# A change to a kernel

A Trainium2 kernel in raw Bass. Each change is traced through the code before it is run; then its result is given, and at the end why.

## The inputs

From the reference program:

~~~python
kernel_name = 'mk_decoder_preln_d1_seqx_r4_f1fa40'
~~~

The reference program's inputs, by name, type and shape:

~~~text
x: float32 [8, 256, 512]
ctx_2048: float32 [8, 256, 512]
mask_Bx1x2048_fk1: float32 [8, 1, 512]
L0_attn_W_qkv: float32 [8192, 512]
L0_attn_W_z: float32 [4096, 512]
L0_attn_W_b: float32 [32, 512]
L0_attn_W_a: float32 [32, 512]
L0_attn_conv_w: float32 [8192, 1, 4]
L0_attn_dt_bias: float32 [32]
L0_attn_A_log: float32 [32]
L0_attn_norm_w: float32 [128]
L0_attn_W_out: float32 [512, 4096]
L0_xattn_Wq: float32 [256, 256]
L0_xattn_bq: float32 [256]
L0_xattn_Wk: float32 [256, 256]
L0_xattn_bk: float32 [256]
L0_xattn_Wv: float32 [256, 256]
L0_xattn_bv: float32 [256]
L0_ffn_W1: float32 [2048, 512]
L0_ffn_W2: float32 [512, 2048]
L0_ffn_W3: float32 [2048, 512]
~~~

## The kernel

This version passes the check below. Parts that the changes do not touch are left out, as marked.

~~~python
from contextlib import ExitStack
import numpy as np
import concourse.bass as bass
from concourse import mybir
F32 = mybir.dt.float32
F32R = mybir.dt.float32r
F16 = mybir.dt.float16
ALU = mybir.AluOpType
ACT = mybir.ActivationFunctionType
AX_X = mybir.AxisListType.X
P = 128
BATCH, SEQ, HID = 8, 256, 512
TILES = BATCH * SEQ // P
TOK = BATCH * SEQ
KT = HID // P
HK, PV, TAPS = 16, 2, 4
NV = HK * PV
# ... lines 18 to 24 left out
LOG_EXP = "natural_log_exp_and_others"
# ... lines 26 to 39 left out
        self.sem, self.n = sem, per_round
# ... lines 41 to 51 left out
class Memory:
    def __init__(self, nc, ctx):
        self.nc, self.ctx = nc, ctx
    def sb(self, name, shape, dt=F32):
        return self.ctx.enter_context(self.nc.sbuf_tensor(name, shape, dt))
    def ps(self, name, shape=(P, 512), dt=F32):
        return self.ctx.enter_context(self.nc.psum_tensor(name, list(shape), dt))
    def sem(self, name):
        return self.nc.alloc_semaphore(name)
    def event(self, name, per_round=1):
        return Event(self.sem(name), per_round)
def layernorm_transposed(nc, tag, x_all, cols, xh, xl, prefetch=None):
    with ExitStack() as ctx:
        m = Memory(nc, ctx)
        stats = m.sb(tag + "stats", [P, TILES, 6])
        mv = m.sb(tag + "mv", [P, TILES, 2])
        rstd = m.sb(tag + "rstd", [P, TILES])
        lnv = m.sb(tag + "lnv", [P, TILES])
        xn = [m.sb(f"{tag}xn{i}", [P, HID]) for i in range(4)]
        bank = [m.ps(f"{tag}bank{i}") for i in range(4)]
        stats_done = m.sem(tag + "stats_done")
        mv_done = m.sem(tag + "mv_done")
        lnv_done = m.sem(tag + "lnv_done")
        rstd_done = m.sem(tag + "rstd_done")
# ... lines 76 to 79 left out
        block = ctx.enter_context(nc.Block())
        if prefetch is not None:
            @block.sync
            def _(sp):
                prefetch(sp)
        @block.vector
        def _(dve):
            with dve.Fori(0, TILES) as i:
                dve.bn_stats(stats[:, bass.ds(i, 1), :].rearrange("p a b -> p (a b)"),
                             x_all[:, bass.ds(i, 1), :].rearrange("p a b -> p (a b)")).then_inc(stats_done, 1)
            dve.wait_ge(stats_done, TILES)
            for i in range(TILES):
                dve.bn_aggr(mv[:, i, :], stats[:, i, :]).then_inc(mv_done, 1)
            dve.wait_ge(rstd_done, 1)
            dve.wait_ge(mv_done, TILES)
# ... lines 95 to 102 left out
            def lower_parts(r):
                for u in range(4):
                    i = r * 4 + u
                    dve.wait_ge(hi_done, i + 1)
                    dve.tensor_tensor(xl[:, :, bass.ds(i * P, P)],
                                      bank[u][:, :].rearrange("p (k t) -> p k t", k=KT),
                                      xh[:, :, bass.ds(i * P, P)].bitcast(F32), ALU.subtract).then_inc(lo_done, 1)
# ... lines 110 to 115 left out
        def _(act):
            act.preload_act_table_set(LOG_EXP)
            act.wait_ge(mv_done, TILES)
            act.activation(lnv[:, :], mv[:, :, 1], ACT.Ln, bias=cols["ln_eps"]).then_inc(lnv_done, 1)
            act.wait_ge(lnv_done, 1)
            act.activation(rstd[:, :], lnv[:, :], ACT.Exp, scale=-0.5).then_inc(rstd_done, 1)
            for i in range(TILES):
                act.wait_ge(turned, i + 1)
                act.activation(xh[:, :, bass.ds(i * P, P)],
                               bank[i % 4][:, :].rearrange("p (k t) -> p k t", k=KT), ACT.Copy).then_inc(hi_done, 1)
        @block.tensor
        def _(pe):
            def four(r):
                for u in range(4):
                    i = r * 4 + u
                    pe.wait_ge(normed, i + 1)
                    if not isinstance(r, int):
                        pe.wait_ge(lo_done, i - 3)
                    for k in range(KT):
                        t = pe.transpose(bank[u][:, k * P:(k + 1) * P], xn[u][:, k * P:(k + 1) * P], cols["ident"])
                    t.then_inc(turned, 1)
            four(0)
            with pe.Fori(1, TILES // 4) as r:
                four(r)
def gates(nc, xh, xl, wab_d, gate_const, cols, beta, decay_rows):
    with ExitStack() as ctx:
# ... lines 142 to 149 left out
        sp = m.sb("gate_sp", [P, TILES, NV])
# ... lines 151 to 155 left out
        loaded, split, product, taken, turned, copied, step, astep = (m.sem(n) for n in (
# ... lines 157 to 159 left out
        block = ctx.enter_context(nc.Block())
        @block.sync
        def _(sync):
            sync.dma_start(w[:, :, :], wab_d).then_inc(loaded, 16)
            sync.wait_ge(rows_done, NSEC)
            sync.dma_start(decay_rows.rearrange("w h t -> h w t"), gt[0:NV, :].rearrange("h (w t) -> h w t", w=NSEC))\
                .then_inc(rows_out, 16)
            sync.wait_ge(rows_out, 16)
        @block.tensor
        def _(pe):
# ... lines 170 to 180 left out
            for i in range(TILES):
                pe.wait_ge(taken, i * P // WIN + 1)
                pe.transpose(bank[i // 8][:, (i % 8) * 2 * NV:(i % 8 + 1) * 2 * NV], gt[:, i * P:(i + 1) * P],
                             cols["ident"][0:2 * NV, 0:2 * NV]).then_inc(turned, 1)
# ... lines 185 to 191 left out
        def _(dve):
            dve.wait_ge(loaded, 16)
# ... lines 194 to 197 left out
            bias = gate_const[:, 0, :].unsqueeze(1).to_broadcast([P, TILES, NV])
            dve.tensor_tensor(u[:, :, :], g[:, :, NV:], bias, ALU.add).then_inc(step, 1)
# ... lines 200 to 214 left out
        def _(act):
            act.preload_act_table_set(LOG_EXP)
            for w in range(NSEC):
                act.wait_ge(product, w + 1)
                act.activation(gt[:, w * WIN:(w + 1) * WIN], wide[w % 2][0:2 * NV, :], ACT.Copy).then_inc(taken, 1)
            for j in range(2):
                act.wait_ge(turned, 8 * (j + 1))
                act.activation(g[:, j * 8:(j + 1) * 8, :], bank[j][:, :].rearrange("p (i h) -> p i h", i=8),
                               ACT.Copy).then_inc(copied, 1)
            act.wait_ge(copied, 2)
            act.activation(eb[:, :, :], g[:, :, 0:NV], ACT.Exp, scale=-1.0).then_inc(astep, 1)
            act.activation(ea[:, :], gate_const[:, 1, :], ACT.Exp).then_inc(astep, 1)
            act.wait_ge(step, 3)
            act.activation(sp[:, :, :], v[:, :, :], ACT.Exp).then_inc(astep, 1)
            act.wait_ge(astep, 3)
            act.activation(sp[:, :, :], sp[:, :, :], ACT.Ln, bias=cols["one"]).then_inc(astep, 1)
            for w in range(NSEC):
                act.wait_ge(rows_turned, (w + 1) * WIN // P)
                act.activation(gt[0:NV, w * WIN:(w + 1) * WIN], (wide + bank)[w][0:NV, :], ACT.Exp).then_inc(rows_done, 1)
def delta_net(nc, y_all, xh, xl, w_d, conv_w, cols, lmask, half_mask, beta, decay_rows):
    with ExitStack() as ctx:
# ... lines 236 to 295 left out
        ident, ident16, ones = cols["ident"], cols["ident16"], cols["ones"]
        block = ctx.enter_context(nc.Block())
# ... lines 298 to 303 left out
        def half(q):
# ... lines 305 to 333 left out
        def pe_norms(pe, t):
            E["ksq"].wait(pe, t, 0)
            E["bt"].wait_before(pe, t)
            pe.matmul(ms[0][:, :], ones, ksq[:, :], start=True, stop=True).then_inc(E["kssp"].sem, 1)
# ... lines 338 to 357 left out
        def pe_out_norms(pe, s, p, more):
# ... lines 359 to 361 left out
            pe.matmul(sum_bank[p][:, :], ones, osq[p][:, :], start=True, stop=True).then_inc(E["oss"].sem, 1)
# ... lines 363 to 501 left out
        def act_conv(act, t, j):
# ... lines 503 to 512 left out
            act.activation(cv[j][:, :], pj[j % 2][:, :], ACT.Copy,
                           scale=conv_t[:, j * TAPS + TAPS - 1:(j + 1) * TAPS])\
               .then_inc(E["c3"].sem, 1)
        def act_gate(act, s, p):
            E["pz"].wait(act, s, p)
            E["sz"].wait_before(act, s)
            act.activation(ez[p][:, :], pj[p][:, :], ACT.Exp, scale=-1.0).then_inc(E["ez"].sem, 1)
            E["g2"].wait_before(act, s)
            act.activation(sz[p][:, :], pj[p][:, :], ACT.Copy).then_inc(E["zc"].sem, 1)
        def act_sigmoid(act, s, p):
            E["e1"].wait(act, s, p)
            act.activation(ez[p][:, :], ez[p][:, :], ACT.Ln).then_inc(E["lz"].sem, 1)
            E["lz"].wait(act, s, p)
            act.activation(ez[p][:, :], ez[p][:, :], ACT.Exp, scale=-1.0).then_inc(E["rz"].sem, 1)
# ... lines 527 to 531 left out
        def act_norms(act, t):
            E["kss"].wait(act, t, 0)
            act.activation(krn[:, :], krn[:, :], ACT.Ln, scale=SS_SCALE).then_inc(E["kln"].sem, 1)
# ... lines 535 to 537 left out
        def act_out_norms(act, s, p):
# ... lines 539 to 542 left out
            act.activation(gat[p][:, :], gat[p][:, :], ACT.Exp, scale=-0.5).then_inc(E["ors"].sem, 1)
# ... lines 544 to 547 left out
        def act_round_gated(act, s, p):
            E["g2"].wait(act, s, p)
            act.activation(g_hi[p][:, :], gat[p][:, :], ACT.Copy).then_inc(E["ghi"].sem, 1)
        def act_section(act, s, bp, hk, prev, nxt, first, more):
            if prev:
                act_out_squares(act, s + -1)
            for c in range(2):
                E["vt"].wait(act, s, c)
                act.activation(v_t[:, c, :], pj[c][:, :], ACT.Copy).then_inc(E["vc"].sem, 1)
# ... lines 557 to 559 left out
            for c in range(2):
# ... lines 561 to 563 left out
                act.activation(t_i[c], tu_bank[c][:, :], ACT.Copy).then_inc(E["tc"].sem, 1)
            if nxt:
                act_conv(act, s + 1, KEY)
            for lv in range(1, LEVELS):
# ... lines 568 to 570 left out
                for c in range(2):
# ... lines 572 to 576 left out
                    else:
                        act.activation(u_f[:, c, :], tu_bank[c][:, :], ACT.Copy).then_inc(E["uc"].sem, 1)
# ... lines 579 to 583 left out
                if lv == 4:
                    E["vc"].wait(act, s, 0)
                    act.activation(v_r[:, :], v_t[:, 0, :], ACT.Copy).then_inc(E["vr"].sem, 1)
# ... lines 587 to 605 left out
            act.activation(d0[:, :], xp[0][:, :], ACT.Copy).then_inc(E["d0"].sem, 1)
# ... lines 607 to 615 left out
            act.activation(d0[:, :], xp[0][:, :], ACT.Copy).then_inc(E["d0"].sem, 1)
# ... lines 617 to 623 left out
        def act_weights(act, hk_w, j):
            w_loaded[j % RING].wait(act, hk_w, 16 * (j // RING) + 15)
            act.activation(piece(j)[0], w_raw[:, j % RING, :], ACT.Copy).then_inc(w_rounded.sem, 1)
        def dve_weights(dve, hk_w, j):
            w_rounded.wait(dve, hk_w, j)
            hi, lo = piece(j)
            dve.tensor_tensor(lo, w_raw[:, j % RING, :], hi.bitcast(F32), ALU.subtract).then_inc(w_split.sem, 1)
# ... lines 631 to 638 left out
        def act_beta(act, t, q):
# ... lines 640 to 642 left out
            for c in range(2):
                o = c * (SEQ + 1) + 1
                act.activation(beta_diag[:, slot(q), o:o + P], ident, ACT.Copy,
                               scale=beta_s[:, 2 * (q // PV) + c, q % PV:q % PV + 1]).then_inc(E["bd"].sem, 1)
# ... lines 647 to 705 left out
        def dve_table(dve, t, b, c, out, kq, done, after):
# ... lines 707 to 710 left out
            dve.tensor_tensor(out[:, b * PV:(b + 1) * PV, sl], dec[:, b:NM:2, sl.start + o:sl.stop + o],
                              kq_bank[kq][:, sl].unsqueeze(1).to_broadcast([P, PV, sl.stop - sl.start]), ALU.mult)\
               .then_inc(E[done].sem, 1)
# ... lines 714 to 725 left out
        def dve_inverse(dve, s):
            E["at"].wait(dve, s, 3)
            for c, sl in enumerate((slice(0, P), slice(SEQ, TRI))):
                dve.scalar_tensor_tensor(out=by_mat(a_n[:, c, :]), in0=a_t[:, :, sl], scalar=-1.0,
                                         in1=ident.unsqueeze(1).to_broadcast([P, NM, P]), op0=ALU.mult,
                                         op1=ALU.add).then_inc(E["an"].sem, 1)
            for c in range(2):
# ... lines 733 to 735 left out
                dve.tensor_tensor(by_mat(u_i[c]), by_mat(a_n[:, c, :]),
                                  lmask[:, :].unsqueeze(1).to_broadcast([P, NM, P]), ALU.mult)\
                   .then_inc(E["u0"].sem, 1)
        def dve_gated(dve, s):
            for p in range(PV):
                E["ors"].wait(dve, s, p)
                dve.scalar_tensor_tensor(out=gat[p][:, :], in0=xp[p][:, :], scalar=cols["norm_w"], in1=gat[p][:, :],
# ... lines 743 to 762 left out
        def dve_section(dve, s, bp, hk, prev, nxt, first, more):
# ... lines 764 to 773 left out
            for lv in range(1, LEVELS):
# ... lines 775 to 779 left out
                for c in range(2 if lv < WIDE else 0):
# ... lines 781 to 783 left out
                    keep = half_mask[:, lv - 1, :].rearrange("p (n i) -> p n i", i=1 << lv).unsqueeze(1)
                    dve.tensor_tensor(out, of, keep.to_broadcast([P, NM, P >> (lv + 1), 1 << lv]), ALU.mult)\
# ... lines 786 to 877 left out
        def load_decays(sp, hk, bp):
# ... lines 879 to 883 left out
            rows = decay_rows[bp, hk * PV:(hk + 1) * PV, :].rearrange("p (b t) -> (p b) t", b=2).unsqueeze(0)
            sp.dma_start(dec[:, :, 1:SEQ + 1], rows.to_broadcast([P, NM, SEQ])).then_inc(rows_in.sem, 16)
            sp.dma_start(dec[:, :, SEQ + 2:], rows[:, :, P:].to_broadcast([P, NM, P])).then_inc(rows_in.sem, 16)
        @block.sync
        def _(sp):
            load_weights(sp, 0, range(4))
            load_decays(sp, 0, 0)
            load_weights(sp, 0, range(4, PIECES))
            for hk in range(HK):
                for bp in range(1, NSEC):
                    load_decays(sp, hk, bp)
                if hk < HK - 1:
                    load_weights(sp, hk + 1, range(4))
                    load_decays(sp, hk + 1, 0)
                    load_weights(sp, hk + 1, range(4, PIECES))
# ... lines 899 to 901 left out
        @block.gpsimd
        def _(pool):
            for i in range(2):
                pool.memset(cin[i][:, :, 0:TAPS - 1], 0.0).then_inc(pads, 1)
            pool.memset(dec[:, :, 0:1], 0.0).then_inc(pads, 1)
            pool.memset(dec[:, :, SEQ + 1:SEQ + 2], 0.0).then_inc(pads, 1)
            pool.memset(beta_diag[:, :, :], 0.0).then_inc(pads, 1)
            for x in x_l[0] + x_l[1]:
                pool.tensor_copy(by_mat(x[:, :]), ident16.unsqueeze(1).to_broadcast([P, NM, P])).then_inc(ones_set, 1)
            for hk in range(HK):
                for bp in range(NSEC):
                    s = hk * NSEC + bp
                    for p in range(PV):
                        pool_silu(pool, s, p)
        @block.scalar
        def _(act):
            act.preload_act_table_set(LOG_EXP)
            run(act, act_prologue, act_section, act_epilogue)
        @block.tensor
        def _(pe):
            run(pe, pe_prologue, pe_section, pe_epilogue)
# ... lines 923 to 952 stand in the diff
UNITS = 2 * BATCH
NEG = 1e6
LEAD = 30
STEPS, SETS = 4 * HH, HH
R_MASK, R_MAX, K_ROWS = 4 * XD, P - 2, P
def cross_attention(nc, x_all, cols, a, down_parts):
    with ExitStack() as ctx:
# ... lines 960 to 966 stand in the diff
        sel = m.sb("sel", [4, 2])
        mcol = m.sb("mask_col", [P, BATCH, 4])
        tn = m.sb("target", [P, 2, HID])
        src = m.sb("source", [P, 2, HID])
# ... lines 971 to 981 left out
        qs = [m.sb(f"q_stack{i}", [K_ROWS, HH, HID], F32R) for i in range(2)]
        ks = [m.sb(f"k_stack{i}", [K_ROWS, HH, HID], F32R) for i in range(2)]
        vz = [m.sb(f"v_placed{i}", [P, 4, HH, 2 * XD]) for i in range(2)]
        half = m.sb("x_half", [P, 2])
# ... lines 986 to 993 left out
        rc = m.sb("recip_den", [P, 4, HH])
        rt = m.sb("recip_masked", [P, 4, HH, XD])
# ... lines 996 to 1004 left out
        E = {n: m.event("x_" + n, k) for n, k in dict(
            tn=2, src=32, mb=16, mr4=16, mbq=1, mval=2, mhi=2, mhs=2, mst=2,
            pq=1, pk=1, pv=1, full=2, hi=2, lo=2, vsb=1, vz=2, st0=16 * 10, st1=16 * 10,
            s1=STEPS, rm=STEPS, mt=4, mxh=4, mxl=4, mr0=64, mr1=64, sw=64, s2=STEPS, ex=STEPS,
            av=SETS, oc=2, dt=1, rc=1, rt=1, rx=1, mix=3, o=1, x=1, hw0=16, hw1=16, hp=1, hc=1, hb=8, hhi=1, hlo=1, hst=32).items()}
        loaded, zeroed, ones_in, blank, blank_odd = (m.sem("x_" + n) for n in ("loaded", "zeroed", "ones_in", "blank", "blank_odd"))
        block = ctx.enter_context(nc.Block())
        def is_first(u):
            return isinstance(u, int) and u == 0
        def batches(eng, start, unit):
            start(eng)
            for u in range(UNITS):
# ... lines 1017 to 1029 stand in the diff
                if not first:
                    E["pv"].wait(sp, b * 2 - 1, 0)
                    E["full"].wait(sp, b * 2 - 1, 1)
                sp.dma_start(src[:, :, :], a["ctx"][b]).then_inc(E["src"].sem, 32)
                sp.dma_start(mr4[:, :], a["mask"][b].to_broadcast([4, HID])).then_inc(E["mr4"].sem, 16)
            def load_mask(b):
                if b:
                    E["full"].wait(sp, b * 2 - 1, 1)
                sp.dma_start(mbp[:, :], a["mask"][b].to_broadcast([P, HID])).then_inc(E["mb"].sem, 16)
            def parts(u, f, side):
                E["hi"].wait(sp, u, side)
                sp.dma_start(parts_d[f, side, 0], qk_hi[side][:, :].bitcast(F32)).then_inc(E["sw"].sem, 16)
                E["lo"].wait(sp, u, side)
                sp.dma_start(parts_d[f, side, 1], qk_lo[side][:, :].bitcast(F32)).then_inc(E["sw"].sem, 16)
            def stack(u, f, e, before):
                if before is not None:
                    E["s2"].wait(sp, before, 16 * e + 15)
                elif u:
                    E["s1"].wait(sp, 0, 16 * e)
                E["sw"].wait(sp, u, 63)
                done = E["st0"] if e == 0 else E["st1"]
                for r in range(4):
                    for side, dst in ((0, qs[f]), (1, ks[f])):
                        part = (r >> 1) if side == 0 else (r & 1)
                        sp.dma_start(dst[r * XD:(r + 1) * XD, QD * e:QD * (e + 1), :].bitcast(F32),
                                     parts_d[f, side, part].rearrange("(j e d) t -> e d j t", e=2, d=XD)[e])\
                            .then_inc(done.sem, 16)
            def stack_masks(b, f, e):
                done = E["st0"] if e == 0 else E["st1"]
                E["mst"].wait(sp, b, 1)
                for side, dst in ((0, qs[f]), (1, ks[f])):
                    sp.dma_start(dst[R_MASK:R_MASK + 4, QD * e:QD * (e + 1), :].bitcast(F32),
                                 mst[:, side, :].bitcast(F32).unsqueeze(1).to_broadcast([4, QD, HID]))\
                        .then_inc(done.sem, 16)
            def load_down(u):
                if u > 1:
                    E["hp"].wait(sp, u - 2, 0)
                sp.dma_start(h_raw[u % 2][:, :], a["f_w2"][:, u, :]).then_inc(E[f"hw{u % 2}"].sem, 16)
            def store_down(u):
                E["hlo"].wait(sp, u, 0)
# ... lines 1070 to 1086 stand in the diff
                    load_down(u)
            start()
            for u in range(UNITS):
                b, f = u // 2, u % 2
                if u < UNITS - 1:
                    stack(u + 1, 1 - f, 1, u - 1 if u else None)
                    stack_masks((u + 1) // 2, 1 - f, 1)
                if u < UNITS - 2:
# ... lines 1095 to 1098 left out
                    stack(u + 2, f, 0, u)
                    stack_masks(b + 1, f, 0)
# ... lines 1101 to 1106 left out
        def pe_queries(pe, u, b, f):
# ... lines 1108 to 1112 left out
            for k in range(2):
                mm = pe.matmul(pb[:, :], wq[:, k, f * P:(f + 1) * P], tn[:, k, :], start=(k == 0), stop=(k == 1))
            mm.then_inc(E["pq"].sem, 1)
        def pe_keys(pe, u, b, f):
            E["full"].wait(pe, u, 0)
            E["src"].wait(pe, b, 31)
            for k in range(2):
                mm = pe.matmul(pb[:, :], wk[:, k, f * P:(f + 1) * P], src[:, k, :], start=(k == 0), stop=(k == 1))
# ... lines 1121 to 1127 stand in the diff
                E["vsb"].wait(pe, u + 1, 0)
            else:
                E["hc"].wait(pe, u - 1, 0)
            E[f"hw{f}"].wait(pe, b, 15)
            pe.matmul(pb[:, :], had[:, :], h_raw[f][:, :], start=True, stop=True).then_inc(E["hp"].sem, 1)
        def pe_source_values(pe, f, keys_before):
# ... lines 1134 to 1138 left out
            for st in range(4):
                for k in range(2):
                    mm = pe.matmul(pb[:, st * P:(st + 1) * P], src[:, k, st * P:(st + 1) * P],
                                   wv[:, k, f * P:(f + 1) * P], start=(st == 0 and k == 0),
                                   stop=(st == 3 and k == 1), skip_group_check=True)
            mm.then_inc(E["pv"].sem, 1)
        def pe_pass1(pe, u, f, n):
# ... lines 1146 to 1154 left out
            pe.matmul(s1[n % 2][:, :], qs[f][0:R_MAX, h, tt * P:(tt + 1) * P], ks[f][0:R_MAX, h, :],
                      start=True, stop=True).then_inc(E["s1"].sem, 1)
        def pe_turn_max(pe, u, g):
# ... lines 1158 to 1164 left out
            pe.transpose(turn[0:8, 0:P], mx[g % 2][:, :], cols["ident"]).then_inc(E["mt"].sem, 1)
        def pe_scores(pe, u, f, n):
# ... lines 1167 to 1174 left out
            pe.matmul(s2[n % 2][:, :], ks[f][:, h, st * P:(st + 1) * P], qs[f][:, h, :],
# ... lines 1176 to 1187 left out
        def pe_denominators(pe, u, t):
            if t == 0:
                E["oc"].wait(pe, u, 1)
            for e in range(2):
                c = 16 * (1 - e)
                mm = pe.matmul(turn[:, 2 * P + t * HH + e:2 * P + (t + 1) * HH:2], nb[e][:, t * P:(t + 1) * P],
                               cols["ident"][:, c:P:32], start=(t == 0 and e == 0), stop=(t == 3 and e == 1),
# ... lines 1195 to 1197 left out
        def pe_spread(pe, u, t):
            if t == 0:
                E["rt"].wait(pe, u, 0)
            mm = pe.matmul(pb[:, t * P:(t + 1) * P], rt[:, t, :, :].rearrange("p h d -> p (h d)"), cols["ident"],
                           start=(t == 0), stop=(t == 3), skip_group_check=True)
# ... lines 1203 to 1213 stand in the diff
            pe_keys(pe, 1, 0, 1)
            for n in range(LEAD):
# ... lines 1216 to 1221 stand in the diff
                ahead = n + LEAD
                if ahead < STEPS:
                    pe_pass1(pe, u, f, ahead)
                elif has1:
                    pe_pass1(pe, u + 1, 1 - f, ahead - STEPS)
# ... lines 1227 to 1258 left out
        @block.tensor
        def _(pe):
            batches(pe, pe_start, pe_unit)
        def act_part(act, u, i):
            E["full"].wait(act, u, i)
            E["sw"].wait_before(act, u)
            act.activation(qk_hi[i][:, :], qk_full[i][:, :], ACT.Copy).then_inc(E["hi"].sem, 1)
        def act_max(act, u, g):
# ... lines 1267 to 1271 left out
            act.activation(mxh[g % 2][:, :], turn[0:8, 0:P], ACT.Copy, scale=-1.0).then_inc(E["mxh"].sem, 1)
        def act_max_rows(act, u, f, g):
            E["mxh"].wait(act, u, g)
            E["mxl"].wait(act, u, g)
            for i, part in enumerate((mxh, mxl)):
                act.dma_start(qs[f][R_MAX + i:R_MAX + i + 1, 2 * g:2 * g + 2, :].bitcast(F32)
                              .rearrange("r h (q t) -> r (h q) t", t=P), part[g % 2][:, :].bitcast(F32))\
                    .then_inc(E[f"mr{g % 2}"].sem, 16)
        def act_out(act, u, e):
            E["av"].wait(act, u, 4 * e + 3)
            E["dt"].wait_before(act, u)
            E["mix"].wait_before(act, u)
            act.activation(nb[e][:, :], av[e][:, :], ACT.Copy).then_inc(E["oc"].sem, 1)
        def act_down_weights(act, u):
            E["hp"].wait(act, u, 0)
# ... lines 1287 to 1296 stand in the diff
        def act_unit(act, u, b, f, has1, has2):
            for n in range(STEPS):
                if n == 3 and not is_first(u):
                    act_out(act, u - 1, 1)
                if n == 20:
# ... lines 1302 to 1307 left out
                act.activation(pt[:, n % RP, :], s2[n % 2][:, :], ACT.Exp).then_inc(E["ex"].sem, 1)
                if n == 16:
                    act_down_weights(act, u)
                if n in (11, 14) and has2:
                    act_part(act, u + 2, n // 14)
# ... lines 1313 to 1317 left out
                    act_max(act, u + 1, n // 8 - 1)
                elif n in (13, 21, 29) and has1:
                    act_max_rows(act, u + 1, 1 - f, n // 8 - 1)
            if not has1:
                act_out(act, u, 1)
# ... lines 1323 to 1335 stand in the diff
            for c in range(2):
                i = b * 2 + c
                dve.tensor_scalar(tn[:, c, :], x_all[:, bass.ds(i, 1), :].rearrange("p a b -> p (a b)"),
                                  mv[:, bass.ds(i, 1), 0], rstd[:, bass.ds(i, 1)], ALU.subtract, ALU.mult)\
# ... lines 1340 to 1342 left out
        def dve_masked(dve, u, b, f, i):
            E[("pq", "pk")[i]].wait(dve, u, 0)
            E["lo"].wait_before(dve, u)
            if i == 0:
                E["mbq"].wait(dve, b, 0)
            dve.scalar_tensor_tensor(out=qk_full[i][:, :], in0=pb[:, :], scalar=bqk[:, i, f:f + 1],
                                     in1=(mbq, mbp)[i][:, :], op0=ALU.add, op1=ALU.mult).then_inc(E["full"].sem, 1)
        def dve_source_values(dve, u, f):
            E["pv"].wait(dve, u, 0)
            E["vz"].wait_before(dve, u)
            dve.tensor_tensor(vsb[:, :, :], pb[:, :].rearrange("p (s d) -> p s d", s=4),
                              bv[:, f * P:(f + 1) * P].unsqueeze(1).to_broadcast([P, 4, P]), ALU.add)\
# ... lines 1355 to 1367 left out
        def dve_recip(dve, u):
            E["dt"].wait(dve, u, 0)
            E["rt"].wait_before(dve, u)
            dve.reciprocal(rc[:, :, :], turn[:, 2 * P:2 * P + 4 * HH].rearrange("p (t h) -> p t h", h=HH)).then_inc(E["rc"].sem, 1)
        def dve_out(dve, u):
            E["rx"].wait(dve, u, 0)
# ... lines 1374 to 1385 stand in the diff
                    dve_max_rest(dve, 0, n // 8 - 1)
        def dve_unit(dve, u, b, f, has1, has2):
            for n in range(STEPS):
                ahead = n + LEAD
# ... lines 1390 to 1405 left out
                if n in (10, 13) and has2:
                    dve_masked(dve, u + 2, b + 1, f, n // 13)
            if not has1:
                dve_recip(dve, u)
# ... lines 1410 to 1416 stand in the diff
            if not first:
                E["st0"].wait_before(pool, b * 2)
                E["st1"].wait_before(pool, b * 2)
            pool.tensor_scalar(mval[:, 0, :], mr4[:, :], -NEG, None, ALU.mult).then_inc(E["mval"].sem, 1)
            pool.tensor_scalar(mval[:, 1, :], mr4[:, :], -1.0, 1.0, ALU.mult, ALU.add).then_inc(E["mval"].sem, 1)
            for i in range(2):
                E["mval"].wait(pool, b, i)
                pool.tensor_copy(mhi[:, i, :], mval[:, i, :]).then_inc(E["mhi"].sem, 1)
            for i in range(2):
                E["mhi"].wait(pool, b, i)
                pool.tensor_scalar(mhi_s[:, i, :], mhi[:, i, :].bitcast(F32), sel[:, i:i + 1], None, ALU.mult)\
                    .then_inc(E["mhs"].sem, 1)
            for i in range(2):
                E["mhs"].wait(pool, b, i)
                pool.tensor_tensor(mst[:, i, :], mval[:, i, :], mhi_s[:, i, :], ALU.subtract)\
                    .then_inc(E["mst"].sem, 1)
        def pool_rest(pool, u, i):
            E["hi"].wait(pool, u, i)
            E["sw"].wait_before(pool, u)
            pool.tensor_tensor(qk_lo[i][:, :], qk_full[i][:, :], qk_hi[i][:, :].bitcast(F32), ALU.subtract)\
                .then_inc(E["lo"].sem, 1)
        def pool_values(pool, u, b, f, before):
# ... lines 1439 to 1443 left out
            for e in range(2):
                pool.tensor_tensor(placed[:, :, :, e, XD * e:XD * (e + 1)], values[:, :, :, e, :],
                                   mcol[:, b, :].unsqueeze(2).unsqueeze(3).to_broadcast([P, 4, QD, XD]), ALU.mult)\
                    .then_inc(E["vz"].sem, 1)
        def pool_mix(pool, u):
            E["oc"].wait(pool, u, 1)
            E["o"].wait_before(pool, u)
            pool.tensor_scalar(nm[:, :], nb[0][:, :], half[:, 0:1], None, ALU.mult).then_inc(E["mix"].sem, 1)
            E["x"].wait_before(pool, u)
            pool.tensor_scalar(rd[:, :], nb[1][:, :], half[:, 1:2], None, ALU.mult).then_inc(E["mix"].sem, 1)
            E["mix"].wait(pool, u, 1)
            pool.tensor_tensor(nm[:, :], nm[:, :], rd[:, :], ALU.add).then_inc(E["mix"].sem, 1)
        def pool_recip(pool, u):
            E["rc"].wait(pool, u, 0)
            E["rx"].wait_before(pool, u)
            pool.tensor_tensor(rt[:, :, :, :], rc[:, :, :].unsqueeze(3).to_broadcast([P, 4, HH, XD]),
                               mcol[:, u // 2, :].unsqueeze(2).unsqueeze(3).to_broadcast([P, 4, HH, XD]), ALU.mult)                .then_inc(E["rt"].sem, 1)
# ... lines 1461 to 1476 left out
        def pool_final(pool, u):
            E["o"].wait(pool, u, 0)
            pool.tensor_tensor(x_all[:, u, :], x_all[:, u, :], rd[:, :], ALU.add).then_inc(E["x"].sem, 1)
        @block.gpsimd
        def _(pool):
# ... lines 1482 to 1494 stand in the diff
            for u in range(UNITS):
                if u < UNITS - 1:
                    pool_values(pool, u + 1, (u + 1) // 2, (u + 1) % 2, u - 1 if u else None)
                if u:
                    pool_mix(pool, u - 1)
                if u < UNITS - 2:
                    pool_rest(pool, u + 2, 0)
                if u:
                    pool_recip(pool, u - 1)
                if u < UNITS - 2:
                    pool_rest(pool, u + 2, 1)
                    if u % 2 == 0:
                        pool_mask(pool, u // 2 + 1, False)
# ... lines 1508 to 1514 left out
def feed_forward(nc, x_all, xh, xl, wd_hi, wd_lo, wd_in, load_down, a):
    with ExitStack() as ctx:
        m = Memory(nc, ctx)
# ... lines 1518 to 1531 left out
        block = ctx.enter_context(nc.Block())
        GROUPS = FC // FG
        @block.sync
        def _(sp):
            def load(g, first):
                for j in range(2 * FG):
                    if j >= 2:
                        w_split.wait(sp, g, 2 * (j - 2) + 1)
                    elif not first:
                        w_split.wait(sp, g - 1, 2 * (j + 2 * FG - 2) + 1)
                    sp.dma_start(raw[:, j % 2, :], a["f_w13"][g * (2 * FG) + j]).then_inc(w_loaded[j % 2].sem, 16)
            load(0, True)
            for g in range(2, GROUPS):
                load_down(sp, g)
            for g in range(1, GROUPS):
                load(g, False)
        @block.gpsimd
        def _(pool):
            def split(g, first):
                for j in range(2 * FG):
                    w_loaded[j % 2].wait(pool, g, 16 * (j // 2) + 15)
                    if not first:
                        E["lp"].wait(pool, g * NW - 1, j // 2)
                    hi, lo = w_hi[:, j // 2, j % 2, :], w_lo[:, j // 2, j % 2, :]
                    pool.tensor_copy(hi, raw[:, j % 2, :]).then_inc(w_split.sem, 1)
                    w_split.wait(pool, g, 2 * j)
                    pool.tensor_tensor(lo, raw[:, j % 2, :], hi.bitcast(F32), ALU.subtract).then_inc(w_split.sem, 1)
            split(0, True)
            for g in range(1, GROUPS):
                split(g, False)
# ... lines 1562 to 1589 left out
        @block.tensor
        def _(pe):
            def group(g, last):
                for w in range(NW):
                    r = g * NW + w
                    for c in range(FG):
                        if c < FG - 1:
                            pe_up(pe, g, r, w, c + 1)
                        elif w < NW - 1:
                            pe_up(pe, g, r + 1, w + 1, 0)
                        elif not last:
                            pe_up(pe, g + 1, r + 1, 0, 0)
                        pe_down(pe, g, r, c)
            pe_up(pe, 0, 0, 0, 0)
            for g in range(GROUPS):
                group(g, g == GROUPS - 1)
        @block.scalar
        def _(act):
            def slices(r):
                for c in range(FG):
                    E["gp"].wait(act, r, c)
                    if c:
                        E["hlo"].wait(act, r, c - 1)
                    else:
                        E["hlo"].wait_before(act, r)
                    act.activation(sg[:, :], gp[c % 2][:, :], ACT.Silu).then_inc(E["sg"].sem, 1)
                    E["hid"].wait(act, r, c)
                    if c >= 2:
                        E["down"].wait(act, r, c - 2)
                    else:
                        E["down"].wait_before(act, r)
                    act.activation(h_hi[c % 2][:, :], hid[:, :], ACT.Copy).then_inc(E["hhi"].sem, 1)
            for r in range(GROUPS * NW):
                slices(r)
        @block.vector
        def _(dve):
            def group(g):
                for w in range(NW):
# ... lines 1628 to 1641 left out
                    for t in range(4):
                        dve.tensor_tensor(x_all[:, 4 * w + t, :], x_all[:, 4 * w + t, :], acc[t][:, :], ALU.add)\
# ... lines 1644 to 1646 left out
def build(nc, a):
    with ExitStack() as ctx:
        m = Memory(nc, ctx)
        y_all = m.sb("x_all", [P, TILES, HID])
        consts = m.sb("consts", [P, P])
        small = m.sb("small", [P, 8])
        ones = m.sb("ones", [P, P])
        cols = dict(ident=consts[:, 0:P], ones=ones[:, :], ln_eps=small[:, 0:1], rms_eps=small[:, 1:2], one=small[:, 2:3],
                    half_ln_scale=small[:, 3:4], norm_w=small[:, 4:5])
        out_v = a["out"].rearrange("b (c p) d -> p (b c) d", p=P)
        with ExitStack() as attn:
            ma = Memory(nc, attn)
            ident16 = ma.sb("ident16", [P, P], F16)
            cols.update(ident16=ident16[:, :])
            xh = ma.sb("xh", [P, KT, TOK], F32R)
            xl = ma.sb("xl", [P, KT, TOK], F32R)
            beta = ma.sb("beta", [P, TILES, NV])
# ... lines 1664 to 1668 left out
            with ExitStack() as c0:
                m0 = Memory(nc, c0)
                lmask32 = m0.sb("lmask32", [P, LEVELS, P])
                loaded, made = m0.sem("const_loaded"), m0.sem("const_made")
                block = c0.enter_context(nc.Block())
                @block.sync
                def _(sp):
                    sp.dma_start(consts[:, :], a["consts"][:, 0:P]).then_inc(loaded, 16)
                    sp.dma_start(lmask32[:, :, :], a["lmask"]).then_inc(loaded, 16)
                    sp.dma_start(conv_w[:, :], a["conv_w"]).then_inc(loaded, 16)
                    sp.dma_start(gate_const[:, :, :], a["gate_const"]).then_inc(loaded, 16)
                    sp.dma_start(small[:, 4:5], a["norm_w"]).then_inc(loaded, 16)
                    xv = a["x"].rearrange("b (c p) d -> p (b c) d", p=P)
                    for i in range(4):
                        sp.dma_start(y_all[:, 4 * i:4 * i + 4, :], xv[:, 4 * i:4 * i + 4, :]).then_inc(loaded, 16)
                    sp.wait_ge(loaded, 144)
                @block.vector
                def _(dve):
                    dve.memset(small[:, 0:1], LN_EPS).then_inc(made, 1)
                    dve.memset(small[:, 1:2], RMS_EPS).then_inc(made, 1)
                    dve.memset(small[:, 2:3], 1.0).then_inc(made, 1)
                    dve.memset(small[:, 3:4], 0.5 * float(np.log(SS_SCALE))).then_inc(made, 1)
                    dve.memset(ones[:, :], 1.0).then_inc(made, 1)
                    dve.wait_ge(loaded, 144)
                    dve.tensor_copy(ident16[:, :], consts[:, 0:P]).then_inc(made, 1)
                    dve.tensor_copy(lmask[:, :], lmask32[:, 0, :]).then_inc(made, 1)
                    for lv in range(1, LEVELS):
                        half = lmask32[:, lv, :].rearrange("p (b r) -> p b r", r=2 << lv)[:, :, 0:1 << lv]
                        dve.tensor_copy(half_mask[:, lv - 1, :].rearrange("p (b i) -> p b i", i=1 << lv), half)\
                           .then_inc(made, 1)
                    dve.wait_ge(made, 6 + LEVELS)
            with nc.cleanup_on_exit():
                layernorm_transposed(nc, "ln1_", y_all, cols, xh, xl)
            with nc.cleanup_on_exit():
                gates(nc, xh, xl, a["w_ab"], gate_const, cols, beta, decay_rows)
# ... lines 1704 to 1725 left out
        with ExitStack() as c9:
            m9 = Memory(nc, c9)
            stored = m9.sem("stored")
            block = c9.enter_context(nc.Block())
            @block.sync
            def _(sp):
                for i in range(4):
                    sp.dma_start(out_v[:, 4 * i:4 * i + 4, :], y_all[:, 4 * i:4 * i + 4, :]).then_inc(stored, 16)
                sp.wait_ge(stored, 64)
def host_layout(i):
# ... lines 1736 to 1745 left out
    wq = i["L0_attn_W_qkv"]
# ... lines 1747 to 1789 left out
~~~

## The check

Each version is built for the chip and then run in the instruction-level simulator with its race detector on. The run must end, and the outputs must be finite and agree with the reference within bounds. A version can fail by a data race, a semaphore race, a deadlock, NaN or inf, wrong values, a read of memory that it has not written, or a refusal by the build. The simulator fills memory that was never written with NaN and refuses most reads of bytes that still belong to an earlier tile.

## Change 1, to the kernel above

~~~diff
--- before.py
+++ after.py
@@ -923,30 +923,6 @@
         @block.vector
         def _(dve):
             run(dve, dve_prologue, dve_section, dve_epilogue)
-def row_stats(nc, tag, x_all, cols, mv, rstd):
-    with ExitStack() as ctx:
-        m = Memory(nc, ctx)
-        stats = m.sb(tag + "stats", [P, TILES, 6])
-        lnv = m.sb(tag + "lnv", [P, TILES])
-        stats_done, mv_done, lnv_done, rstd_done = (m.sem(tag + n) for n in ("stats_done", "mv_done", "lnv_done",
-                                                                             "rstd_done"))
-        block = ctx.enter_context(nc.Block())
-        @block.vector
-        def _(dve):
-            with dve.Fori(0, TILES) as i:
-                dve.bn_stats(stats[:, bass.ds(i, 1), :].rearrange("p a b -> p (a b)"),
-                             x_all[:, bass.ds(i, 1), :].rearrange("p a b -> p (a b)")).then_inc(stats_done, 1)
-            dve.wait_ge(stats_done, TILES)
-            for i in range(TILES):
-                dve.bn_aggr(mv[:, i, :], stats[:, i, :]).then_inc(mv_done, 1)
-        @block.scalar
-        def _(act):
-            act.preload_act_table_set(LOG_EXP)
-            act.wait_ge(mv_done, TILES)
-            act.activation(lnv[:, :], mv[:, :, 1], ACT.Ln, bias=cols["ln_eps"]).then_inc(lnv_done, 1)
-            act.wait_ge(lnv_done, 1)
-            act.activation(rstd[:, :], lnv[:, :], ACT.Exp, scale=-0.5).then_inc(rstd_done, 1)
-            act.wait_ge(rstd_done, 1)
 XS, XH, XD = 256, 16, 16
 HH = XH // 2
 QD = HH // 2
@@ -960,7 +936,10 @@
         m = Memory(nc, ctx)
         mv = m.sb("x_mv", [P, TILES, 2])
         rstd = m.sb("x_rstd", [P, TILES])
-        row_stats(nc, "x_", x_all, cols, mv, rstd)
+        stats = m.sb("x_stats", [P, TILES, 6])
+        lnv = m.sb("x_lnv", [P, TILES])
+        stats_done, mv_done, lnv_done, rstd_done = (m.sem("x_" + n) for n in ("stats_done", "mv_done", "lnv_done", "rstd_done"))
+        first_in = m.sem("x_first_in")
         wq, wk, wv = (m.sb(n, [P, 2, XS]) for n in ("wq", "wk", "wv"))
         bqk = m.sb("bqk", [P, 2, 2])
         bv = m.sb("bv", [P, XS])
@@ -1017,13 +996,10 @@
                 unit(eng, u, u // 2, u % 2, u < UNITS - 1, u < UNITS - 2)
         @block.sync
         def _(sp):
-            for dst, key in ((wq[:, :, :], "x_wq"), (wk[:, :, :], "x_wk"), (wv[:, :, :], "x_wv"),
-                             (bqk[:, :, :], "x_bqk"), (bv[:, :], "x_bv"), (sel[:, :], "x_sel"),
-                             (mcol[:, :, :], "mask_col"), (half[:, :], "x_half")):
-                sp.dma_start(dst, a[key]).then_inc(loaded, 16)
-            sp.wait_ge(blank, 2)
-            sp.wait_ge(blank_odd, 2)
-            for f in range(2):
+            def weights(pairs, done):
+                for dst, key in pairs:
+                    sp.dma_start(dst, a[key]).then_inc(done, 16)
+            def ones_row(f):
                 sp.dma_start(ks[f][R_MAX:R_MAX + 2, :, :].bitcast(F32).rearrange("r h (q t) -> r (h q) t", t=P),
                              cols["ones"][0:2, :].unsqueeze(1).to_broadcast([2, HH * 4, P])).then_inc(ones_in, 16)
             def load(b, first):
@@ -1070,17 +1046,25 @@
                 for i, part in enumerate((h_hi, h_lo)):
                     sp.dma_start(down_parts[i, :, u, :], part[:, :].bitcast(F32)).then_inc(E["hst"].sem, 16)
             def start():
+                weights(((wq[:, :, :], "x_wq"), (bqk[:, :, :], "x_bqk"), (wk[:, :, :], "x_wk")), first_in)
                 load_mask(0)
                 load(0, True)
+                weights(((wv[:, :, :], "x_wv"), (bv[:, :], "x_bv"), (sel[:, :], "x_sel"), (mcol[:, :, :], "mask_col"),
+                         (half[:, :], "x_half")), loaded)
                 for side in range(2):
                     parts(0, 0, side)
-                for e in range(2):
-                    stack(0, 0, e, None)
-                    stack_masks(0, 0, e)
+                stack(0, 0, 0, None)
+                sp.wait_ge(blank, 2)
+                stack_masks(0, 0, 0)
+                stack(0, 0, 1, None)
+                stack_masks(0, 0, 1)
+                ones_row(0)
                 for side in range(2):
                     parts(1, 1, side)
                 stack(1, 1, 0, None)
+                sp.wait_ge(blank_odd, 2)
                 stack_masks(0, 1, 0)
+                ones_row(1)
                 load_mask(1)
                 sp.dma_start(had[:, :], a["consts"][:, 2 * P:3 * P]).then_inc(loaded, 16)
                 for u in range(2):
@@ -1121,7 +1105,7 @@
             mm.then_inc(E["pk"].sem, 1)
         def pe_down_weights(pe, u, b, f, has1, has2):
             if is_first(u):
-                pe.wait_ge(loaded, 16 * 9)
+                pe.wait_ge(loaded, 16 * 6)
             if has2:
                 E["full"].wait(pe, u + 2, 1)
             elif has1:
@@ -1203,11 +1187,10 @@
             if t == 3:
                 mm.then_inc(E["rx"].sem, 1)
         def pe_start(pe):
-            pe.wait_ge(loaded, 16 * 8)
-            pe.wait_ge(ones_in, 32)
-            pe.wait_ge(zeroed, 2)
+            pe.wait_ge(first_in, 16 * 3)
             pe_queries(pe, 0, 0, 0)
             pe_keys(pe, 0, 0, 0)
+            pe.wait_ge(loaded, 16 * 5)
             pe_source_values(pe, 0, 0)
             E["vsb"].wait(pe, 0, 0)
             pe_queries(pe, 1, 0, 1)
@@ -1216,6 +1199,8 @@
                 pe_pass1(pe, 0, 0, n)
                 if n in (9, 17, 25):
                     pe_turn_max(pe, 0, n // 8 - 1)
+            pe.wait_ge(ones_in, 32)
+            pe.wait_ge(zeroed, 2)
         def pe_unit(pe, u, b, f, has1, has2):
             for n in range(STEPS):
                 pe_scores(pe, u, f, n)
@@ -1287,10 +1272,24 @@
             E["hlo"].wait_before(act, u)
             act.activation(h_buf[0][:, :], pb[:, :], ACT.Copy, scale=float(np.float32(1 / np.sqrt(FH))))\
                .then_inc(E["hc"].sem, 1)
+        def act_rstd(act, lo, hi):
+            act.wait_ge(mv_done, hi)
+            act.activation(lnv[:, lo:hi], mv[:, lo:hi, 1], ACT.Ln, bias=cols["ln_eps"]).then_inc(lnv_done, 1)
+            act.wait_ge(lnv_done, 1 if lo == 0 else 2)
+            act.activation(rstd[:, lo:hi], lnv[:, lo:hi], ACT.Exp, scale=-0.5).then_inc(rstd_done, 1)
+        def act_blank(act, t):
+            act.activation(t[R_MASK:, :, :].rearrange("p h (q t) -> p (h q) t", t=P),
+                           cols["ones"][R_MASK:, :].unsqueeze(1).to_broadcast([P - R_MASK, HH * 4, P]), ACT.Copy,
+                           scale=0.0).then_inc(blank_odd, 1)
         def act_start(act):
-            for u in range(2):
-                for i in range(2):
-                    act_part(act, u, i)
+            act_rstd(act, 0, 2)
+            act_blank(act, qs[1])
+            for i in range(2):
+                act_part(act, 0, i)
+            act_blank(act, ks[1])
+            for i in range(2):
+                act_part(act, 1, i)
+            act_rstd(act, 2, TILES)
             for g in range(3):
                 act_max(act, 0, g)
                 act_max_rows(act, 0, 0, g)
@@ -1323,13 +1322,15 @@
         @block.scalar
         def _(act):
             act.preload_act_table_set(LOG_EXP)
-            for t in (qs[1], ks[1]):
-                act.activation(t[R_MASK:, :, :].rearrange("p h (q t) -> p (h q) t", t=P),
-                               cols["ones"][R_MASK:, :].unsqueeze(1).to_broadcast([P - R_MASK, HH * 4, P]), ACT.Copy,
-                               scale=0.0).then_inc(blank_odd, 1)
-            act.wait_ge(loaded, 16 * 8)
             batches(act, act_start, act_unit)
+        def dve_stats(dve, lo, hi):
+            for i in range(lo, hi):
+                dve.bn_stats(stats[:, i, :], x_all[:, i, :]).then_inc(stats_done, 1)
+            dve.wait_ge(stats_done, hi)
+            for i in range(lo, hi):
+                dve.bn_aggr(mv[:, i, :], stats[:, i, :]).then_inc(mv_done, 1)
         def dve_target(dve, b, first):
+            dve.wait_ge(rstd_done, 1 if first else 2)
             if not first:
                 E["pq"].wait(dve, b * 2 - 1, 0)
                 E["full"].wait(dve, b * 2 - 1, 0)
@@ -1374,12 +1375,16 @@
             E["mix"].wait(dve, u, 2)
             dve.tensor_tensor(rd[:, :], nm[:, :], pb[:, :], ALU.mult).then_inc(E["o"].sem, 1)
         def dve_start(dve):
+            dve_stats(dve, 0, 2)
             dve_target(dve, 0, True)
+            dve.wait_ge(first_in, 16 * 3)
             for i in range(2):
                 dve_masked(dve, 0, 0, 0, i)
+            dve.wait_ge(loaded, 16 * 5)
             dve_source_values(dve, 0, 0)
             for i in range(2):
                 dve_masked(dve, 1, 0, 1, i)
+            dve_stats(dve, 2, TILES)
             for n in range(LEAD):
                 dve_maximum(dve, 0, n)
                 if n in (10, 18, 26):
@@ -1410,7 +1415,6 @@
                 dve_out(dve, u)
         @block.vector
         def _(dve):
-            dve.wait_ge(loaded, 16 * 8)
             batches(dve, dve_start, dve_unit)
         def pool_mask(pool, b, first):
             E["mr4"].wait(pool, b, 15)
@@ -1482,13 +1486,13 @@
             for t in (qs[0], ks[0]):
                 pool.memset(t[R_MASK:, :, :].bitcast(F32), 0.0).then_inc(blank, 1)
             pool.wait_ge(blank, 2)
+            for i in range(2):
+                pool_rest(pool, 0, i)
+            pool.wait_ge(loaded, 16 * 5)
+            pool_mask(pool, 0, True)
             for f in range(2):
                 pool.memset(vz[f][:, :, :, :], 1.0).then_inc(zeroed, 1)
-            pool.wait_ge(loaded, 16 * 8)
             pool.wait_ge(zeroed, 2)
-            for i in range(2):
-                pool_rest(pool, 0, i)
-            pool_mask(pool, 0, True)
             pool_values(pool, 0, 0, 0, None)
             for i in range(2):
                 pool_rest(pool, 1, i)
~~~

### Trace

1. Hunks in order.
 - `row_stats` goes, with its block and its final `act.wait_ge(rstd_done, 1)`.
 - `stats`, `lnv`, four stats semaphores and `first_in` now live in `cross_attention`.
 - The sync preamble is split into `weights(...)` (3 DMAs on `first_in`, 5 on `loaded`) and `ones_row(f)`.
 - `start()` reorders stacks, masks, ones rows and blank waits.
 - `pe_down_weights` waits `loaded` for 96. `pe_start` waits `first_in` 48, then `loaded` 80, with `ones_in` and `zeroed` moved after the pass-1 lead.
 - ACT gains `act_rstd` and `act_blank`; DVE gains `dve_stats` in two parts and a `rstd_done` wait in `dve_target`.
 - Pool moves `pool_rest(0, i)` and `pool_mask` before the `vz` memsets.

2. Statistics. `dve_stats(0, 2)` raises `stats_done` to 2, waits 2, and aggregates tiles 0 and 1 (`mv_done` 2). `act_rstd(0, 2)` waits 2, writes `lnv[:, 0:2]`, waits `lnv_done` 1 and writes `rstd[:, 0:2]` (`rstd_done` 1). `dve_target(0)` waits 1, which also covers its read of `mv` on the same engine. Second part: 14 more give `stats_done` 16 and `mv_done` 16; ACT waits 16, then `lnv_done` 2, then `rstd_done` 2. Later targets wait 2. Column sets 0:2 and 2:16 are disjoint, so DVE writing `mv[:, 2]` does not touch what ACT reads in part one.

3. Could `rstd_done` 2 never arrive? ACT reaches `act_rstd(2, 16)` after `act_part(1, 1)`, which needs `full`. DVE issues `dve_masked(1, ...)` before `dve_stats(2, TILES)`, and neither waits on the second `rstd_done`. No cycle.

4. Could `x_all` change under the late statistics? `pool_final(u)` writes tile `u` only after `E["o"]`, which DVE raises in `dve_out`, later in DVE's stream than the statistics. Tiles 0 and 1 were read in part one. The second `stats_done` wait for 16 confirms that all the reads finished.

5. Weight counts. `first_in`: wq, bqk, wk, so 48. PE waits 48 before `pe_queries`; DVE waits 48 before `bqk` is used. `loaded`: wv, bv, sel, mcol, half, so 80. PE waits 80 before `wv`, DVE before `bv`, Pool before `sel`, `mcol` and `half`. ACT drops its wait; its printed operands include `qk_full`, `mv`, `pb`, `turn`, `mxl`, `s2`, `av`, the constants and its own buffers, and none is loaded here. `had` makes 96, matching `16 * 6`.

6. Could `had` help meet a wait for 80 while a weight is missing? The Trainium skill's DMA bandwidth and descriptors page warns that two DMAs in flight on one semaphore can fill each other's counts. `had` is issued after `load_mask(1)`, which waits `full` (1, 1); DVE raises that after passing `loaded` 80. All five have therefore landed.

7. Blanks of `qs[0]`/`ks[0]`, rows 64 to 127. `stack(0, 0, 0)` writes rows 0 to 63, on partitions disjoint from the memset's. `sp.wait_ge(blank, 2)` precedes `stack_masks(0, 0, 0)` (rows 64 to 67), and each of `st0`, `st1` has 8 + 2 DMAs = 160. A full count of `st0` or `st1` includes masks issued behind that wait, so it orders the blank too. The head lines of `pe_pass1` are left out; if they wait for that full count, as the event size of 160 indicates, rows 68 to 125 are initialised.

8. Ones rows. `pe_pass1` reads `0:R_MAX` = 0:126; `ones_row(0)` writes 126 and 127. No overlap, and it sits behind `blank`. `pe_scores` reads `ks` with all 128 rows, but only after `pe.wait_ge(ones_in, 32)`, which sits between the lead and `pe_unit`. `act_max_rows` writes `qs[0]` rows 126 and 127 after the maxima, hence after pass 1 and so after the blank. `ones_row` touches only `ks`.

9. Odd buffers. `act_blank` for `qs[1]` and `ks[1]` raises `blank_odd` to 2. `stack(1, 1, 0)` writes rows 0 to 63 only; then `wait_ge(blank_odd, 2)` precedes masks and `ones_row(1)`. The loop's `stack(1, 1, 1)` masks come later in the same queue. The ACT operands are the earlier ones: start partition 64, 64 rows, scale 0.

10. Is there a cycle around `ones_in` 32? SP needs `parts(0)`: `hi` from ACT, `lo` from Pool. Pool waits only its own `blank` before `pool_rest(0, i)`. Then `loaded` 80 and `pool_mask` give `mst`, which opens `stack_masks(0, 0, 0)`. `parts(1)` needs `lo` (1, i): Pool passes `zeroed` and `pool_values(0)`, which depends on `vsb`; DVE gives `vsb` after `loaded` 80. ACT's `act_part(1)` follows its own blank and `sw` of unit 0, already issued. `stack(1, 1, 0)` waits `s1` of step 0, which PE issues before waiting on `ones_in`. PE therefore passes at 32.

11. Stack semaphores across units: `st0` of unit 1 is raised after `s1` step 0, and `st1` of unit 1 after `s1` step 16, the first step of heads 4 to 7. Unit 0's counts are complete by then if pass 1 waits as in step 7.

12. `vz`: Pool's memsets precede `wait_ge(zeroed, 2)` and `pool_values`; PE waits `zeroed` before `pe_unit`. PE's early work does not read `vz`.

13. Removed barrier of the `row_stats` block. The block now starts directly after the previous phase. Its waits were for `mv` and `rstd`, replaced in step 2. PE's first query reads `tn` through `pe_queries`, whose wait lines are left out. `tn` was already produced inside this block, so that wait was already needed there.

14. Space: `stats` 384 bytes and `lnv` 64 bytes per partition now stay live, and one semaphore is added. The total cannot be formed from the printed lines; the growth is small.

15. Weighing. No fault was found. The riskiest new access is pass 1 on `ks[0]` rows 68 to 125 without the old `ones_in` wait; `sp.wait_ge(blank, 2)` before `stack_masks(0, 0, 0)` closes it through the full `st0`/`st1` count. Residual doubt lies in left-out waits and the space total. The forecast is that the version passes.

Verdict before the run: it passes the check (chance of passing: 87 in 100).

### Result

The version passed the check. It also gave the right result on a Trainium2 chip.

## Why change 1 passed

A near version failed with a data race:

~~~text
RaceCondition: Serialization hazard (Pool instruction with Q7 core 0 writing SBUF partitions 64-79 then Pool instruction with Q7 core 4 writing SBUF partitions 64-79): the earlier instruction is Pool instruction #152 and engine Pool is only synchronized with Pool instructions through #150 when the current instruction issues; two Q7 cores both reading, or both writing, the same 16 SBUF partitions at the same time can corrupt data and hang the Pool engine (seen on trn2 hardware). Make the Pool engine wait for the earlier instruction's completion before it issues the current one.
Earlier instruction:
[cut]
~~~

From that version to this one:

~~~diff
--- before.py
+++ after.py
@@ -1486,4 +1486,5 @@
             for t in (qs[0], ks[0]):
                 pool.memset(t[R_MASK:, :, :].bitcast(F32), 0.0).then_inc(blank, 1)
+            pool.wait_ge(blank, 2)
             for i in range(2):
                 pool_rest(pool, 0, i)
~~~

The easiest place to break was the moved `pool_rest(pool, 0, i)`. The two memsets of `t[R_MASK:, :, :]` start at partition 64, so Q7 core 0 serves partitions 64-79. `pool_rest` writes `qk_lo[i][:, :]` from partition 0, where core 4 serves partitions 64-79. The tensors differ, yet two cores write the same 16 partitions.

The line that keeps them apart is `pool.wait_ge(blank, 2)`, since each memset raises `blank` by 1. Inside `pool_rest`, the wait on `E["hi"]` follows ACT's rounding, which does not depend on these memsets. Before the change, `zeroed` and `loaded` waits also stood between; the move leaves `blank` alone next to the call.

The near version lacks exactly that line. Its message names core 0, then core 4, both writing partitions 64-79, with Pool synchronized only through #150 while the earlier instruction is #152. The pair is likely the last memset (`ks[0]`) and the first `pool_rest` subtraction.

The deciding rule, that two cores must not write the same 16 partitions at once, comes from the message. The Trainium skill's GPSIMD reference supports its basis: consecutive Pool instructions are no barrier between Q7 cores.

The trace in hindsight. The verdict rested on steps 2 to 12, but none tested the Pool core overlap. Step 10 saw "Pool waits only its own `blank` before `pool_rest(0, i)`" and used it only to rule out a cycle, and step 15 ranked pass 1 on `ks[0]` as the riskiest access. The trace was right on its other orderings but missed what the `blank` wait protects on Pool. Steps 7, 11 and 13 leaned on left-out wait lines, and step 14 left the space total open. The result settles these for this version: the build accepts it, the check finds no fault, and the chip run was also right.

To carry over. When a reorder puts a Pool instruction starting at partition 0 directly behind Pool writes starting at partition 64, check for a completion wait between them, even if their tensors differ: the Q7 cores are counted from each operand's start partition.
